# A change to a kernel

A Trainium2 kernel in raw Bass. Each change is traced through the code before it is run; then its result is given, and at the end why.

## The inputs

From the reference program:

~~~python
kernel_name = 'mk_gnn_preln_d2_gnn_r16_51bd5f'
~~~

The reference program's inputs, by name, type and shape:

~~~text
x: float32 [6250, 128]
src: int32 [100000]
dst: int32 [100000]
L0_gnn_Wl1: float32 [128, 384]
L0_gnn_bl1: float32 [384]
L0_gnn_Wr1: float32 [128, 384]
L0_gnn_br1: float32 [384]
L0_gnn_att1: float32 [3, 128]
L0_gnn_bc1: float32 [384]
L0_gnn_g1: float32 [128]
L0_gnn_be1: float32 [128]
L0_gnn_Wl2: float32 [128, 384]
L0_gnn_bl2: float32 [384]
L0_gnn_Wr2: float32 [128, 384]
L0_gnn_br2: float32 [384]
L0_gnn_att2: float32 [3, 128]
L0_gnn_bc2: float32 [384]
L0_gnn_g2: float32 [128]
L0_gnn_be2: float32 [128]
L0_gnn_W1: float32 [384, 128]
L0_gnn_b1: float32 [128]
L0_gnn_W2: float32 [768, 128]
L0_gnn_b2: float32 [128]
L1_gnn_qTrans: float32 [128, 128]
L1_gnn_kTrans: float32 [128, 128]
L1_gnn_vTrans: float32 [128, 128]
L1_gnn_ln_scale: float32 [128]
L1_gnn_ln_bias: float32 [128]
~~~

## The kernel

This version passes the check below. Parts that the changes do not touch are left out, as marked.

~~~python
from contextlib import ExitStack
import concourse.bass as bass
from concourse import mybir
F32 = mybir.dt.float32
BF16 = mybir.dt.bfloat16
F16 = mybir.dt.float16
I32 = mybir.dt.int32
ALU = mybir.AluOpType
ACT = mybir.ActivationFunctionType
AX_X = mybir.AxisListType.X
PE, DVE = mybir.EngineType.PE, mybir.EngineType.DVE
ds = bass.ds
P = 128
N, D = 6250, 128
E = 100000
H = 3
HD = H * D
DW = D + 2
HE = H * DW
NB = -(-N // P)
NPAD = NB * P
TAIL = N - (NB - 1) * P
EC = 125
COLS = E // EC
CU = 8
RROWS = COLS // CU
DEEP = 16
# ... lines 28 to 33 left out
G = 4
GS = 2
GROUPS = -(-((E + N + NB * (GS * P - 1)) // (GS * P)) // 16) * 16
T_DST = GROUPS * GS
CT = 16
CG = CT // GS
CROW = CT + 1
CR = H * CROW
SPARE = NB * HE
MIDDLE = T_DST * P // 2
T_SRC = -(-((E + NB * (P - 1)) // P) // (2 * G)) * 2 * G
# ... lines 45 to 47 left out
LH = 8
KV = 2 * D
VW = D + LH
# ... lines 51 to 54 left out
class Order:
    def __init__(self, eng, sem):
        self.eng, self.sem, self.n = eng, sem, 0
    def __call__(self, ins):
        ins.then_inc(self.sem, 1)
        self.n += 1
        self.eng.wait_ge(self.sem, self.n)
        return self.n
def later(g, n=1):
    return not isinstance(g, int) or g >= n
def reused(j):
    return later(j)
def snapped(eng, value):
    return value if isinstance(value, int) else eng.snap(value)
def pipeline(eng, groups, stages, unroll=2, number=False):
    ahead, behind = max(lead for lead, _ in stages), min(lead for lead, _ in stages)
    def at(turn, s):
# ... lines 72 to 91 left out
class Carver:
    def __init__(self, area):
        self.area, self.at = area, 0
    def __call__(self, words, dtype=F32, parts=P):
        assert self.at + words <= self.area.shape[1], (self.at, words, self.area.shape)
        v = self.area[0:parts, self.at:self.at + words]
        self.at += words
        return v if dtype == F32 else v.bitcast(dtype)
class Core:
    def __init__(self, nc, ctx):
# ... lines 102 to 104 left out
        self.node = sb("node_area", [P, NODE_W], F32)
        self.feat = sb("feat_area", [P, 2 * NPAD + WORK_W], F32)
        self.y2 = self.feat[:, 0:NPAD]
        self.hT = self.feat[:, NPAD:2 * NPAD]
        self.work = self.feat[:, 2 * NPAD:2 * NPAD + WORK_W]
# ... lines 110 to 116 left out
        self.ident = sb("ident", [P, P], F32)
# ... lines 118 to 128 left out
        self.psum = ctx.enter_context(nc.psum_tensor("bank", [P, 8 * 512], F32))
        self.bank = [self.psum[:, i * 512:(i + 1) * 512] for i in range(8)]
        def dram(name, shape, dt):
            return nc.dram_tensor(name, shape, dt, kind="Internal").ap()
# ... lines 133 to 138 left out
        self.xl = dram("xl_table", [NPAD, HE], F32)
# ... lines 140 to 143 left out
    def sem(self, name):
        s = self.nc.alloc_semaphore(name)
        self.passing.append(s)
        return s
# ... lines 148 to 152 left out
            def _(sp):
                for s in self.passing:
                    sp.sem_clear(s)
# ... lines 156 to 158 left out
def constants(k, io, by_src):
    nc = k.nc
    cut = Carver(k.node)
# ... lines 162 to 164 left out
    made, filled, order, stored = k.sem("c_iota"), k.sem("c_fill"), k.sem("c_order"), k.sem("c_stored")
    with nc.Block() as block:
        @block.gpsimd
        def _(pool):
            nc.gpsimd.iota(row_i, pattern=[[1, P]], base=0, channel_multiplier=0).then_inc(made, 1)
            nc.gpsimd.iota(part_i, pattern=[[1, 1]], base=0, channel_multiplier=1).then_inc(made, 1)
            nc.gpsimd.iota(tile_i, pattern=[[1, TG]], base=0, channel_multiplier=TG).then_inc(made, 1)
            nc.gpsimd.iota(k.node_i[:, :], pattern=[[P, NB]], base=0, channel_multiplier=1).then_inc(made, 1)
            nc.gpsimd.iota(long_i, pattern=[[1, T_SRC]], base=0, channel_multiplier=0).then_inc(made, 1)
# ... lines 174 to 191 left out
        def _(sp):
            sp.wait_ge(filled, 1)
            sp.dma_start(k.rec_d.rearrange("(p s) f -> p (s f)", p=P), fill_d).then_inc(stored, 16)
            sp.wait_ge(stored, 16)
def sort_by_dst(k, io, beside):
    nc = k.nc
    cut = Carver(k.node)
    HALF = CU // 2
    raw = {"src": cut(CU * EC, I32, RROWS), "dst": cut(CU * EC, I32, RROWS)}
    rows = {"src": cut(CU * EC, F32, RROWS), "dst": cut(CU * EC, F32, RROWS)}
    lo_i = cut(CU * EC, I32, RROWS)
    lo_b = cut(CU * P // 2, F16, RROWS)
    key = {"src": cut(COLS, F32, EC), "dst": cut(COLS, F32, EC)}
    key_i = cut(COLS, I32, EC)
    part_i = cut(COLS, I32, EC)
    lo, hi = cut(COLS // 2, BF16, EC), cut(COLS // 2, BF16, EC)
    cnt4, cnt, start = cut(HALF * NB), cut(NB), cut(NB)
    table0 = cut(HALF * NB)
    tot_i, tiles_f, tend, tbase = cut(NB, I32), cut(NB), cut(NB), cut(NB)
    self_pos = cut(NB, I32)
    self_rec = cut(2 * NB, I32).rearrange("p (b f) -> p b f", f=2)
    blk_f, blk_i = cut(TG), cut(TG, I32)
    junk = cut(NB)
    W = HALF * NB
    oh_lo = [cut(HALF * P // 2, BF16).rearrange("p (u m) -> p u m", u=HALF) for _ in range(2)]
    oh_hi = [cut(W // 2, BF16, EC) for _ in range(2)]
    hi3 = [v.rearrange("p (u m) -> p u m", u=HALF) for v in oh_hi]
    lo_bc = [cut(HALF * P, F16) for _ in range(HALF)]
# ... lines 220 to 225 left out
    records = Records(k, beside.pay)
    pos_d = records.pos
    def one_hot_rows(out, part, col, width):
        shape = [EC, HALF, width]
        return nc.vector.tensor_tensor(out, k.iota_b[0:EC, 0:width].unsqueeze(1).to_broadcast(shape),
                                       part[:, ds(col, HALF)].unsqueeze(2).to_broadcast(shape), ALU.is_equal)
    loaded, order, lo_ready = k.sem("k_loaded"), k.sem("k_order"), k.sem("k_lo_ready")
    rows_ready, turned, stored, keys_done = k.sem("k_rows"), k.sem("k_turned"), k.sem("k_stored"), k.sem("k_copied")
    with nc.Block() as block:
        @block.sync
        def _(sp):
            for name in ("dst", "src"):
                sp.dma_start(raw[name], io[name].rearrange("(r e) -> r e", r=RROWS)).then_inc(loaded, 16)
            sp.wait_ge(lo_ready, 1)
            sp.dma_start(k.lo_edge.rearrange("(r e) -> r e", r=RROWS), lo_b).then_inc(stored, 16)
            sp.wait_ge(stored, 16)
        @block.vector
        def _(dve):
            do = Order(dve, order)
            dve.wait_ge(loaded, 32)
            nc.vector.tensor_copy(rows["dst"], raw["dst"]).then_inc(rows_ready, 1)
            nc.vector.tensor_copy(rows["src"], raw["src"]).then_inc(rows_ready, 1)
# ... lines 248 to 251 left out
            for n, name in enumerate(("dst", "src")):
                for half in range(2):
                    dve.wait_ge(turned, 2 * n + half + 1)
# ... lines 255 to 265 left out
        def _(pe):
            for n, name in enumerate(("dst", "src")):
                pe.wait_ge(rows_ready, n + 1)
                for half in range(2):
                    for g in range(4):
                        c = (4 * half + g) * EC
                        last = nc.tensor.transpose(k.bank[2 * n + half][0:EC, g * RROWS:(g + 1) * RROWS],
                                                   rows[name][:, c:c + EC], k.ident[0:RROWS, 0:RROWS])
                    last.then_inc(turned, 1)
# ... lines 275 to 281 left out
        def _(dve):
            nc.vector.memset(cnt4[:, NB:W], 0.0)
            nc.vector.tensor_copy(cnt4[:, 0:NB], k.valid[:, :]).then_inc(blank, 1)
            with dve.Fori(0, halves // HU) as i:
                for n in range(HU):
                    s = n % 2
                    dve.wait_ge(oh_free[s], HU // 2 * i + n // 2 + 1)
                    c = HU * HALF * i + n * HALF
                    one_hot_rows(oh_lo[s][0:EC], lo, c, P)
                    one_hot_rows(hi3[s], hi, c, NB).then_inc(oh_ready[s], 1)
        @block.scalar
        def _(act):
            beside.count(act)
# ... lines 295 to 308 left out
    order, cnt_ready, summed = k.sem("t_order"), k.sem("t_cnt"), k.sem("t_summed")
    blk_ready, stored, scattered = k.sem("t_blk"), k.sem("t_stored"), k.gather_sem("t_scat")
    with nc.Block() as block:
# ... lines 312 to 340 left out
        def _(pe):
            pe.wait_ge(cnt_ready, 1)
            nc.tensor.matmul(k.bank[1][:, 0:NB], k.ones[:, :], cnt, start=True, stop=True)
            nc.tensor.matmul(k.bank[2][:, 0:NB], k.upper[:, :], cnt, start=True, stop=True).then_inc(summed, 1)
        @block.sync
        def _(sp):
            sp.wait_ge(blk_ready, 1)
            sp.dma_start(k.block_d.rearrange("(p g) -> p g", p=P), blk_i).then_inc(stored, 16)
            sp.wait_ge(stored, 16)
    bc_ready = [k.sem(f"r_bc{s}") for s in range(HALF)]
    names = ("init", "coarse", "fine", "onehotT", "onehot", "flipped", "lo_rows", "matched", "earlier", "updated", "looked",
             "multiplied", "ranked")
    (inited, coarse_set, fine_set, ohT_ready, hi_set, flipped, lo_set, matched, earlier_set, updated, looked, multiplied,
     ranked) = (k.sem(f"r_{n}") for n in names)
    run = k.bank[3][:, 0:W]
    look = [k.bank[4 + n][:, 0:W] for n in range(2)]
# ... lines 357 to 362 stand in the diff
        def _(sp):
            def load_keys(j, s):
                if s % 2:
                    return
                h = R * j + s
                if reused(j):
                    sp.wait_ge(ohT_ready, h - R + 2)
                sp.dma_start(lo_bc[s // 2], k.lo_edge[ds(h * (HALF * P), 2 * HALF * P)].partition_broadcast(P)
                             ).then_inc(bc_ready[s // 2], 16)
# ... lines 372 to 377 stand in the diff
                h = R * j + s
                if later(h):
                    act.wait_ge(updated, h)
# ... lines 381 to 384 left out
                nc.scalar.copy(coarse[s % 2], run).then_inc(coarse_set, 1)
            def keep_rows(j, s):
# ... lines 387 to 390 left out
                nc.scalar.copy(oh_lo[s % 2].rearrange("p u m -> p (u m)"), flip[s % 2]).then_inc(lo_set, 1)
            def mark_earlier(j, s):
                h = R * j + s
                act.wait_ge(matched, h + 1)
                if later(h, 2):
                    act.wait_ge(looked, h - 1)
                nc.scalar.activation(earlier[s % 2], match[s % 2], ACT.Relu).then_inc(earlier_set, 1)
# ... lines 398 to 403 stand in the diff
            def flip_keys(j, s):
                h = R * j + s
                pe.wait_ge(ohT_ready, h + 1)
# ... lines 407 to 447 left out
                    last = nc.tensor.matmul(look[s % 2][:, u * NB:(u + 1) * NB], earlier[s % 2][0:EC, u * P:(u + 1) * P],
                                            hi3[s % 2][:, u, :], start=False, stop=True, skip_group_check=True)
                last.then_inc(looked, 1)
# ... lines 451 to 456 stand in the diff
                h = R * j + s
                if later(h, 2):
                    dve.wait_ge(looked, h - 1)
# ... lines 460 to 474 left out
            def read_table(j, s):
# ... lines 476 to 479 left out
                nc.vector.tensor_tensor(prod[s % 2], look[s % 2][0:EC, :], oh_hi[s % 2], ALU.mult).then_inc(multiplied, 1)
            def slots(j, s):
                h = R * j + s
                dve.wait_ge(multiplied, h + 1)
                with nc.allow_low_precision(reason="a slot is a whole number below 2**24"):
                    nc.vector.tensor_reduce(pos_d[:, ds(HALF * h, HALF)], prod[s % 2].rearrange("p (u m) -> p u m", u=HALF),
                                            AX_X, ALU.add).then_inc(ranked, 1)
# ... lines 487 to 492 stand in the diff
                n = P if b < NB - 1 else TAIL
                pool.indirect_dma_start(k.rec_d, bass.IndirectOffsetOnAxis(ap=self_pos[0:n, b:b + 1], axis=0),
                                        self_rec[0:n, b, :], None).then_inc(scattered, 16)
            records.write(pool, ranked)
            pool.wait_ge(scattered, 16 * NB)
class Records:
    def __init__(self, k, pay):
        self.k, self.pay = k, pay
        self.pos = k.gather_col[0:EC, 0:COLS]
        self.written = [k.gather_sem(f"r_written{s}") for s in range(DEEP)]
    def write(self, pool, ranked):
        k = self.k
        for c in range(COLS):
            n, turn = c % DEEP, c // DEEP
# ... lines 507 to 509 left out
            if turn:
                pool.wait_ge(self.written[n], 16 * turn)
                pool.nop(nofuse=True)
            pool.indirect_dma_start(k.rec_d, bass.IndirectOffsetOnAxis(ap=self.pos[:, c:c + 1], axis=0),
                                    self.pay[:, c, :], None).then_inc(self.written[n], 16)
        for n in range(DEEP):
            pool.wait_ge(self.written[n], 16 * (COLS // DEEP))
def block_tiles(k, do, total, tot_i, tiles_f, tend, tbase, blk_f, blk_i, junk, whole=1):
# ... lines 518 to 529 left out
class SortBySrc:
    def __init__(self, k):
        self.k = k
        cut = Carver(k.feat)
        self.key_i, self.hi = cut(COLS, I32, EC), cut(COLS, F32, EC)
        self.away = [cut(COLS, F32, EC) for _ in range(2)]
        self.oh = [cut(COLS, F32, EC) for _ in range(2)]
        self.rank = cut(COLS, F32, EC)
        self.term = [cut(COLS, F32, EC) for _ in range(2)]
# ... lines 539 to 545 stand in the diff
        self.piece = [cut(COLS, F32, EC) for _ in range(2)]
        self.to_tile = [cut(T_SRC // 2, F16, EC) for _ in range(MOVE)]
        self.to_lane = [cut(P, F16, EC) for _ in range(MOVE)]
        self.at_lane = [cut(P // 2, F16, EC) for _ in range(MOVE)]
        names = ("order", "away", "counted", "summed", "blk", "stored", "based", "oh", "term", "kept")
        (self.order, self.away_ready, self.counted, self.summed, self.blk_ready, self.stored, self.based, self.oh_ready,
         self.term_ready, self.kept) = (k.sem(f"s_{n}") for n in names)
        self.halves = [slice(0, COLS // 2), slice(COLS // 2, COLS)]
        self.total = [k.bank[0][0:EC, 0:COLS // 2], k.bank[1][0:EC, 0:COLS // 2]]
# ... lines 555 to 559 left out
    def one_hot(self, act, n, b, out, **sums):
        nc, k, away = self.k.nc, self.k, self.away[n % 2]
        nc.scalar.activation(away, self.hi, ACT.Abs, scale=-1.0, bias=k.iota_f[0:EC, b:b + 1]).then_inc(self.away_ready, 1)
        act.wait_ge(self.away_ready, n + 1)
        return nc.scalar.activation(out, away, ACT.Relu, scale=-1.0, bias=k.ones[0:EC, 0:1], **sums)
# ... lines 565 to 569 left out
    def on_scalar(self, act):
        for b in range(NB):
            if b >= 2:
                act.wait_ge(self.term_ready, b - 1)
                act.wait_ge(self.oh_ready, b - 1)
            else:
                act.wait_ge(self.counted, NB)
            self.one_hot(act, NB + b, b, self.oh[b % 2]).then_inc(self.oh_ready, 1)
    def on_vector(self, dve):
        k, nc, rank = self.k, self.k.nc, self.rank
        do = Order(dve, self.order)
# ... lines 581 to 584 left out
        do(nc.vector.scalar_tensor_tensor(out=self.first, in0=self.tbase[0:EC, :], scalar=float(P),
                                          in1=k.bank[2][0:EC, NB:2 * NB], op0=ALU.mult, op1=ALU.add))
# ... lines 587 to 598 left out
    def on_tensor(self, pe):
# ... lines 600 to 610 left out
    def on_sync(self, sp):
        k = self.k
        sp.wait_ge(self.blk_ready, 1)
        sp.dma_start(k.block_s.rearrange("(p g) -> p g", p=P), self.blk_i).then_inc(self.stored, 16)
        sp.wait_ge(self.stored, 16)
    def permute(self):
# ... lines 617 to 619 left out
        cut = Carver(k.node)
        zero = cut(half // 2, F16, EC)
        low_f, high_f, both = cut(T_SRC), cut(T_SRC), cut(T_SRC, I32)
        low_i, rows = cut(T_SRC, I32), [cut(P // 2, BF16) for _ in range(-(-T_SRC // P))]
# ... lines 624 to 627 left out
        def on_vector(dve):
# ... lines 629 to 642 left out
            def shape(j, s, c):
# ... lines 644 to 674 left out
        def on_tensor(pe):
# ... lines 676 to 696 left out
        def on_scalar(act):
# ... lines 698 to 706 left out
        def on_sync(sp):
            sp.dma_start(row_i, k.block_s.rearrange("(o t) -> o t", o=1)).then_inc(loaded, 16)
            for n, row in enumerate(rows):
                t = min(P, T_SRC - n * P)
                sp.wait_ge(rows_set, n + 1)
                sp.dma_start(k.lo_slot_src[n * P * P:(n * P + t) * P].rearrange("(t m) -> t m", m=P), row[0:t, :]
                             ).then_inc(stored, 16)
            sp.wait_ge(stored, 16 * len(rows))
        return on_vector, on_scalar, on_tensor, on_sync
def slot_tables(k, rec, block_dram, gathered, key, tag):
    nc = k.nc
    cut = Carver(k.wide)
# ... lines 719 to 728 left out
    of_group, moves, stay, at = cut(GROUPS, F32, 1), cut(GROUPS, F32, 1), cut(GROUPS, F32, 1), cut(GROUPS, F32, 1)
    loaded, order, rows_ready, turned = (k.sem(f"l{tag}_loaded"), k.sem(f"l{tag}_order"), k.sem(f"l{tag}_rows"),
                                         k.sem(f"l{tag}_turned"))
    lo_ready, stored, edges_set = k.sem(f"l{tag}_lo"), k.sem(f"l{tag}_stored"), k.sem(f"l{tag}_edges")
    stay_set, spread, gates_set = k.sem(f"l{tag}_stay"), k.sem(f"l{tag}_spread"), k.sem(f"l{tag}_gates")
    rec_rows = rec.rearrange("(p s) f -> p s f", p=P)
    with nc.Block() as block:
# ... lines 736 to 806 left out
        def _(pe):
            pe.wait_ge(rows_ready, 1)
            for n, rows in enumerate((node_f, lo_f)):
                for half, (g0, g1) in enumerate(((0, 4), (4, TG))):
# ... lines 811 to 813 left out
                    last.then_inc(turned, 1)
# ... lines 815 to 823 left out
def key_rows(k, out, lo_col, tile, n):
    shape = [P, n, P]
    return k.nc.vector.tensor_tensor(out.rearrange("p (u m) -> p u m", u=n), k.iota_f[:, :].unsqueeze(1).to_broadcast(shape),
                                     lo_col[:, ds(tile, n)].unsqueeze(2).to_broadcast(shape), ALU.is_equal)
def load_nodes(sp, x, area, loaded):
    whole = (NB - 1) * P
    sp.dma_start(area[:, 0:(NB - 1) * D].rearrange("p (b d) -> p b d", d=D),
                 x[0:whole, :].rearrange("(b p) d -> p b d", p=P)).then_inc(loaded, 16)
    sp.dma_start(area[0:TAIL, (NB - 1) * D:NB * D], x[whole:N, :]).then_inc(loaded, 16)
def center(k, do, dve, x, xc, square, mean, rstd, eps, sq_ready, squared, var_ready, rooted):
# ... lines 834 to 836 left out
    do(nc.vector.tensor_reduce(mean, x3, AX_X, ALU.add))
    do(nc.vector.tensor_scalar(mean, mean, 1.0 / D, None, ALU.mult))
    nc.vector.tensor_tensor(xc3, x3, mean.unsqueeze(2).to_broadcast([P, NB, D]), ALU.subtract).then_inc(sq_ready, 1)
    dve.wait_ge(squared, 1)
    do(nc.vector.tensor_reduce(rstd, square.rearrange("p (b d) -> p b d", d=D), AX_X, ALU.add))
    nc.vector.tensor_scalar(rstd, rstd, 1.0 / D, eps, ALU.mult, ALU.add).then_inc(var_ready, 1)
    dve.wait_ge(rooted, 1)
    do(nc.vector.reciprocal(rstd, rstd))
# ... lines 845 to 851 stand in the diff
    stage = [cut(P) for _ in range(2)]
    names = ("loaded", "order", "sq_ready", "squared", "var", "rooted", "ready", "cleared")
    loaded, order, sq_ready, squared, var_ready, rooted, ready, cleared = (k.sem(f"n{tag}_{n}") for n in names)
# ... lines 855 to 902 stand in the diff
    bias = [cut(local_w) for _ in bias_rows]
    stage = [cut(P) for _ in range(2)]
    out = [cut(gather_w) for _ in range(2)]
    att_bc = cut(HD) if att is not None else None
    loaded, order, weights_set = k.sem(f"w{tag}_loaded"), k.sem(f"w{tag}_order"), k.sem(f"w{tag}_weights")
    names = ("staged", "done", "copied", "kept", "stored")
# ... lines 909 to 982 stand in the diff
    V = 4
    W = GS * HE
    cut = Carver(k.wide)
    ring = cut(U * W)
    ring4 = ring.rearrange("p (t h w) -> p t h w", h=H, w=DW)
# ... lines 988 to 991 left out
    index = [cut(CT, I32) for _ in range(2)]
    att_w = cut(HE)
# ... lines 994 to 996 left out
    fwd, bwd, local, peak, shift, ex = (cut(P, F32, CR) for _ in range(6))
# ... lines 998 to 1010 left out
    index_set, lo_ready, gate_set = ([k.sem(f"a{tag}_{n}{s}") for s in range(2)] for n in ("index", "lo", "gate"))
    names = ("loaded", "order", "preset", "picked", "looked", "added", "weighed", "reduced", "placed", "weighted",
             "byvec", "summed", "acced", "fixed")
    (loaded, order, preset, picked, looked, added, weighed, reduced, placed, weighted, byvec, summed, acced,
     fixed) = (k.sem(f"a{tag}_{n}") for n in names)
    names = ("turned", "scanned", "endsT", "seq", "carried", "carryT", "m1", "dropped", "m2", "shifted", "exped", "back",
             "weights", "faded", "lane", "dimmed")
    (turned, scanned, endsT, seq_set, carried, carryT, m1_set, dropped, m2_set, shifted, exped, back, weights, faded,
     lane_set, dimmed) = (k.sem(f"a{tag}_{n}") for n in names)
    def chunk(j, s):
        return 2 * j + s // CG
    with nc.Block() as block:
        @block.gpsimd
        def _(pool):
            def gather(j, s):
# ... lines 1026 to 1030 left out
                for u in range(GS):
                    at = s * W + u * HE
# ... lines 1033 to 1038 left out
        def _(sp):
# ... lines 1040 to 1059 left out
            def load_gates(j, s):
# ... lines 1061 to 1066 left out
                for h in range(H):
                    sp.dma_start(gate[n][h * CROW:h * CROW + CT, :], k.gates[ds(chunk(j, s) * CT, CT), :]
                                 ).then_inc(gate_set[n], 16)
                    for d in range(2):
                        at = d * CR + h * CROW + 1 - d
# ... lines 1072 to 1075 left out
        def _(pe):
# ... lines 1077 to 1090 left out
            def sums(j, s):
# ... lines 1092 to 1097 left out
                for u in range(GS):
                    at = s * W + u * HE
# ... lines 1100 to 1102 left out
            def turn(j, s):
                if s % CG != CG - 1:
                    return
                c = chunk(j, s)
                pe.wait_ge(reduced, U * j + s + 1)
                if later(c):
                    pe.wait_ge(shifted, c)
                pe.nop(nofuse=True)
                nc.tensor.transpose(rows_in, score[s // CG], k.ident[:, :]).then_inc(turned, 1)
# ... lines 1112 to 1137 left out
        def _(act):
# ... lines 1139 to 1155 left out
            def reduce(j, s):
# ... lines 1157 to 1164 left out
                for u in range(GS):
                    for h in range(H):
                        at = z[s % V][:, u * HE + h * DW:u * HE + (h + 1) * DW]
                        to = h * CROW + s % CG * GS + u
# ... lines 1169 to 1172 left out
        def _(dve):
# ... lines 1174 to 1222 left out
            def weight(j, s):
# ... lines 1224 to 1226 left out
                rows = ring4[:, s * GS:(s + 1) * GS, H - 1, :]
# ... lines 1228 to 1230 left out
            def add_up(j, s):
# ... lines 1232 to 1238 left out
                to = into[(s - 3) % 4]
# ... lines 1240 to 1309 left out
            def spread_weights(j, s):
# ... lines 1311 to 1314 left out
                rows = ring4[:, n * CT:(n + 1) * CT, :, D]
# ... lines 1316 to 1328 left out
def node_layer(k, row_biases, mats, outs, tag):
    nc = k.nc
    cut = Carver(k.work)
    M = len(mats)
    bias = [cut(HD) for _ in row_biases]
# ... lines 1334 to 1336 left out
    rows = [cut(HD) for _ in range(2)]
    turned_rows = [cut(HD) for _ in range(2)]
    loaded, order = k.sem(f"m{tag}_loaded"), k.sem(f"m{tag}_order")
    names = ("rows", "turned", "copied", "done", "kept")
    rows_set, turned, copied, done, kept = ([k.sem(f"m{tag}_{n}{s}") for s in range(2)] for n in names)
    col_biases = [v for _, v, _ in outs if v is not None]
    n_loads = M + len(row_biases) + len(col_biases)
    with nc.Block() as block:
        @block.sync
        def _(sp):
            for b, v in zip(bias, row_biases):
                sp.dma_start(b, v.partition_broadcast(P)).then_inc(loaded, 16)
            for m, v in enumerate(mats):
                sp.dma_start(w[:, m * HD:(m + 1) * HD].rearrange("p (h n) -> p h n", h=H),
                             v.rearrange("(h p) n -> p h n", p=P)).then_inc(loaded, 16)
            load_cols(nc, sp, col, col_biases, loaded)
        @block.tensor
        def _(pe):
            pe.wait_ge(loaded, 16 * n_loads)
            def turn(j, s):
                pe.wait_ge(rows_set[s], j + 1)
                if reused(j):
                    pe.wait_ge(copied[s], j)
                for h in range(H):
                    last = nc.tensor.transpose(k.bank[s][:, h * P:(h + 1) * P], rows[s][:, h * P:(h + 1) * P], k.ident[:, :])
                last.then_inc(turned[s], 1)
            def products(j, s):
                pe.wait_ge(copied[s], j + 1)
                if reused(j):
                    pe.wait_ge(kept[s], j)
                for m in range(M):
                    for h in range(H):
                        last = nc.tensor.matmul(k.bank[2 + s][:, m * P:(m + 1) * P], w[:, (m * H + h) * P:(m * H + h + 1) * P],
                                                turned_rows[s][:, h * P:(h + 1) * P], start=(h == 0), stop=(h == H - 1))
                last.then_inc(done[s], 1)
            pipeline(pe, NB, [(1, turn), (0, products)])
        @block.scalar
        def _(act):
            def copy(j, s):
                act.wait_ge(turned[s], j + 1)
                if reused(j):
                    act.wait_ge(done[s], j)
                nc.scalar.copy(turned_rows[s], k.bank[s][:, 0:HD]).then_inc(copied[s], 1)
            pipeline(act, NB, [(0, copy)])
        @block.vector
        def _(dve):
# ... lines 1383 to 1398 left out
            def keep(j, s):
                dve.wait_ge(done[s], j + 1)
                c = 0
                for m, (area, v, adds) in enumerate(outs):
                    to = area[:, ds((2 * j + s) * P, P)]
# ... lines 1404 to 1409 left out
                last.then_inc(kept[s], 1)
            pipeline(dve, NB, [(2, biased), (0, keep)])
def batch_norm(k, y, gamma, beta, scale, shift, tag):
    nc = k.nc
    cut = Carver(k.work[:, 0:400])
# ... lines 1415 to 1417 left out
    loaded, order, rooted, var_set = (k.sem(f"v{tag}_{n}") for n in ("loaded", "order", "rooted", "var"))
    with nc.Block() as block:
        @block.sync
        def _(sp):
            load_cols(nc, sp, cols, (gamma, beta), loaded)
        @block.scalar
        def _(act):
            act.wait_ge(var_set, 1)
            nc.scalar.activation(scale, scale, ACT.Sqrt).then_inc(rooted, 1)
        @block.vector
        def _(dve):
            do = Order(dve, order)
# ... lines 1430 to 1433 left out
            nc.vector.tensor_scalar(scale, agg[:, 1:2], 1e-5, None, ALU.add).then_inc(var_set, 1)
            dve.wait_ge(rooted, 1)
            do(nc.vector.reciprocal(scale, scale))
            dve.wait_ge(loaded, 32)
# ... lines 1438 to 1450 stand in the diff
    with nc.Block() as block:
        @block.scalar
        def _(act):
            nc.scalar.activation(k.hT, k.hT, ACT.Relu, bias=shift, scale=scale).then_inc(done, 1)
            act.wait_ge(done, 1)
def residual_rows(k, io, scale, shift):
    nc = k.nc
    cut = Carver(k.work)
    stage = [cut(P) for _ in range(2)]
    xr = k.hT
    loaded, cleared = k.sem("e_loaded"), k.sem("e_cleared")
    staged, turned, kept = ([k.sem(f"e_{n}{s}") for s in range(2)] for n in ("staged", "turned", "kept"))
    with nc.Block() as block:
        @block.sync
        def _(sp):
            sp.wait_ge(cleared, 1)
            load_nodes(sp, io["x"], xr, loaded)
        @block.scalar
        def _(act):
            def relu(j, s):
                if reused(j):
                    act.wait_ge(turned[s], j)
                nc.scalar.activation(stage[s], k.y2[:, ds((2 * j + s) * P, P)], ACT.Relu, bias=shift,
                                     scale=scale).then_inc(staged[s], 1)
            pipeline(act, NB, [(0, relu)])
        @block.tensor
        def _(pe):
            def turn(j, s):
                pe.wait_ge(staged[s], j + 1)
                if reused(j):
                    pe.wait_ge(kept[s], j)
                nc.tensor.transpose(k.bank[s][:, 0:P], stage[s], k.ident[:, :]).then_inc(turned[s], 1)
            pipeline(pe, NB, [(0, turn)])
        @block.vector
        def _(dve):
            nc.vector.memset(xr[:, (NB - 1) * D:NB * D], 0.0).then_inc(cleared, 1)
            dve.wait_ge(loaded, 32)
            def add(j, s):
                at = ds((2 * j + s) * P, P)
                dve.wait_ge(turned[s], j + 1)
                nc.vector.tensor_tensor(k.y2[:, at], k.bank[s][:, 0:P], xr[:, at], ALU.add).then_inc(kept[s], 1)
            pipeline(dve, NB, [(0, add)])
def edge_attention(k, q_area, acc):
# ... lines 1494 to 1496 left out
    cut = Carver(k.wide)
# ... lines 1498 to 1502 left out
    att = [cut(G * LH) for _ in range(2)]
# ... lines 1504 to 1509 left out
    cleared, picked, looked, multiplied, att_set, clipped, exped, weighed, summed, added = (k.sem(f"f_{n}") for n in names)
    with nc.Block() as block:
# ... lines 1512 to 1524 left out
        def _(sp):
            def load(j, s):
# ... lines 1527 to 1557 left out
        def _(act):
            def weights(j, s):
                g = U * j + s
                act.wait_ge(clipped, g + 1)
                if later(g, 2):
                    act.wait_ge(summed, G * g - G)
                nc.scalar.activation(w4[s % 2][:, :, D:VW], att[s % 2].rearrange("p (u h) -> p u h", u=G),
                                     ACT.Exp).then_inc(exped, 1)
            pipeline(act, groups, [(0, weights)], U)
        @block.vector
        def _(dve):
# ... lines 1569 to 1610 left out
            def add(u):
                def fn(j, s, g):
# ... lines 1613 to 1615 left out
                    to = acc[:, ds(columns[u], VW)]
# ... lines 1617 to 1620 left out
def finish(k, io, acc, h, x, scratch, square):
    nc = k.nc
    cut = Carver(k.work)
    mean, rstd, recip = cut(NB), cut(NB), cut(NB * LH)
    gain, bias = cut(D), cut(D)
    names = ("loaded", "order", "sq_ready", "squared", "var", "rooted", "ready", "stored")
    loaded, order, sq_ready, squared, var_ready, rooted, ready, stored = (k.sem(f"z_{n}") for n in names)
    acc3 = acc.rearrange("p (b w) -> p b w", w=VW)
    rows = scratch
    rows3 = rows.rearrange("p (b d) -> p b d", d=D)
    with nc.Block() as block:
        @block.sync
        def _(sp):
            sp.dma_start(gain, io["L1_gnn_ln_scale"].partition_broadcast(P)).then_inc(loaded, 16)
            sp.dma_start(bias, io["L1_gnn_ln_bias"].partition_broadcast(P)).then_inc(loaded, 16)
            sp.wait_ge(ready, 1)
            whole = (NB - 1) * P
            sp.dma_start(io["out"][0:whole, :].rearrange("(b p) d -> p b d", p=P),
                         rows[:, 0:(NB - 1) * D].rearrange("p (b d) -> p b d", d=D)).then_inc(stored, 16)
            sp.dma_start(io["out"][whole:N, :], rows[0:TAIL, (NB - 1) * D:NB * D]).then_inc(stored, 16)
            sp.wait_ge(stored, 32)
        @block.scalar
        def _(act):
            act.wait_ge(sq_ready, 1)
            nc.scalar.activation(square, rows, ACT.Square).then_inc(squared, 1)
            act.wait_ge(var_ready, 1)
            nc.scalar.activation(rstd, rstd, ACT.Sqrt).then_inc(rooted, 1)
        @block.vector
        def _(dve):
# ... lines 1650 to 1653 left out
            do(nc.vector.tensor_tensor(rows3.rearrange("p b (h d) -> p b h d", h=LH),
                                       acc3[:, :, 0:D].rearrange("p b (h d) -> p b h d", h=LH),
                                       r3.unsqueeze(3).to_broadcast([P, NB, LH, D // LH]), ALU.mult))
            do(nc.vector.tensor_tensor(rows, rows, h, ALU.add))
            center(k, do, dve, rows, rows, square, mean, rstd, 1e-6, sq_ready, squared, var_ready, rooted)
            do(scale_rows(k, rows, rstd))
            dve.wait_ge(loaded, 32)
            do(nc.vector.tensor_tensor(rows3, rows3, gain.unsqueeze(1).to_broadcast([P, NB, D]), ALU.mult))
            do(nc.vector.tensor_tensor(rows3, rows3, bias.unsqueeze(1).to_broadcast([P, NB, D]), ALU.add))
            nc.vector.tensor_tensor(rows, rows, x, ALU.add).then_inc(ready, 1)
def program(nc, io):
    with ExitStack() as ctx:
        k = Core(nc, ctx)
        g = {n: io[f"L0_gnn_{n}"] for n in ("bl1", "bc1", "g1", "be1", "bl2", "bc2", "g2", "be2", "W1", "b1", "W2", "b2")}
        scale = ctx.enter_context(nc.sbuf_tensor("bn_scale", [P, 1], F32))
        shift = ctx.enter_context(nc.sbuf_tensor("bn_shift", [P, 1], F32))
# ... lines 1670 to 1676 stand in the diff
        batch_norm(k, k.hT, g["g1"], g["be1"], scale[:, :], shift[:, :], "1")
        relu_in_place(k, scale[:, 0:1], shift[:, 0:1], "1")
        k.recycle()
        gat_layer(k, io, 2)
        node_layer(k, (g["bl2"], g["bc2"]), (g["W2"][0:HD, :],), ((k.y2, None, True),), "2")
        batch_norm(k, k.y2, g["g2"], g["be2"], scale[:, :], shift[:, :], "2")
        residual_rows(k, io, scale[:, 0:1], shift[:, 0:1])
        k.recycle()
        q_area, acc, h = k.node[:, 0:NPAD], k.node[:, NPAD:NPAD + NB * VW], k.node[:, NPAD + NB * VW:2 * NPAD + NB * VW]
        norm_to_features(k, k.y2, h, q_area, None, "3")
        node_tables(k, (io["L1_gnn_kTrans"], io["L1_gnn_vTrans"]), (io["L1_gnn_qTrans"],), KV, D, k.kv, q_area, (), None, "3")
        edge_attention(k, q_area, acc)
        finish(k, io, acc, h, k.y2, q_area, k.hT)
# ... lines 1690 to 1692 left out
def kernel(**inputs):
# ... lines 1694 to 1697 left out
    arrays, io = {}, {}
    for name in _INS:
        a = np.ascontiguousarray(inputs[name])
        arrays[f"in_{name}"] = a
        io[name] = nc.dram_tensor(f"in_{name}", a.shape, mybir.dt.from_np(a.dtype), kind="ExternalInput").ap()
    io["out"] = nc.dram_tensor("out_0", (N, D), F32, kind="ExternalOutput").ap()
# ... lines 1704 to 1706 left out
~~~

## The check

Each version is built for the chip and then run in the instruction-level simulator with its race detector on. The run must end, and the outputs must be finite and agree with the reference within bounds. A version can fail by a data race, a semaphore race, a deadlock, NaN or inf, wrong values, a read of memory that it has not written, or a refusal by the build. The simulator fills memory that was never written with NaN and refuses most reads of bytes that still belong to an earlier tile.

## Change 1, to the kernel above

~~~diff
--- before.py
+++ after.py
@@ -357,6 +357,10 @@
     match = [k.bank[6 + n][:, 0:HALF * P] for n in range(2)]
     flip = [k.bank[n][:, 0:HALF * P] for n in range(2)]
     move_on_vector, move_on_scalar, move_on_tensor, move_on_sync = beside.permute()
+    norm_on_sync, norm_on_scalar, norm_on_tensor, norm_on_vector = norm_parts(
+        k, k.y2, k.node[:, 0:NPAD], k.node[:, NPAD:2 * NPAD], io["x"], "0")
+    table_on_sync, table_on_scalar, table_on_tensor, table_on_vector = table_parts(*layer_tables(k, io, 1))
+    sorted_src = k.sem("r_sorted")
     R = CU
     with nc.Block() as block:
         @block.sync
@@ -372,6 +376,9 @@
             pipeline(sp, halves, [(0, load_keys)], R)
             beside.on_sync(sp)
             move_on_sync(sp)
+            sp.sem_inc(sorted_src, 1)
+            norm_on_sync(sp)
+            table_on_sync(sp)
         @block.scalar
         def _(act):
             def round_table(j, s):
@@ -398,6 +405,8 @@
             pipeline(act, halves, [(0, round_table), (1, keep_rows), (1, mark_earlier)], R)
             beside.on_scalar(act)
             move_on_scalar(act)
+            norm_on_scalar(act)
+            table_on_scalar(act)
         @block.tensor
         def _(pe):
             nc.tensor.matmul(run, k.ident[:, :], table0, start=True, stop=True).then_inc(inited, 1)
@@ -451,6 +460,8 @@
             pipeline(pe, halves, [(1, flip_keys), (1, match_keys), (0, keep_clock), (0, update), (0, look_up), (0, count_earlier)], R)
             beside.on_tensor(pe)
             move_on_tensor(pe)
+            norm_on_tensor(pe)
+            table_on_tensor(pe)
         @block.vector
         def _(dve):
             def high_rows(j, s):
@@ -487,6 +498,9 @@
             pipeline(dve, halves, [(0, split_table), (-1, read_table), (2, key_columns), (-1, slots), (1, high_rows)], R)
             beside.on_vector(dve)
             move_on_vector(dve)
+            dve.wait_ge(sorted_src, 1)
+            norm_on_vector(dve)
+            table_on_vector(dve)
         @block.gpsimd
         def _(pool):
             for b in range(NB):
@@ -539,7 +553,7 @@
         self.lane, self.first = cut(NB, F32, EC), cut(NB, F32, EC)
         self.tot_i, self.tiles_f, self.tend, self.tbase = cut(NB, I32), cut(NB), cut(NB), cut(NB)
         self.blk_f, self.blk_i, self.junk = cut(TG), cut(TG, I32), cut(NB)
-        self.pay = cut(2 * COLS, I32, EC).rearrange("p (c f) -> p c f", f=2)
+        self.pay = k.feat[0:EC, -2 * COLS:].bitcast(I32).rearrange("p (c f) -> p c f", f=2)
         self.iota = cut(T_SRC // 2, F16, EC)
         self.pos_i, self.part_i, self.dst_i = cut(COLS, I32, EC), cut(COLS, I32, EC), cut(COLS, I32, EC)
         self.lane_f, self.tile_f = cut(COLS, F32, EC), cut(COLS, F32, EC)
@@ -845,7 +859,7 @@
 def scale_rows(k, rows, by):
     rows3 = rows.rearrange("p (b d) -> p b d", d=D)
     return k.nc.vector.tensor_tensor(rows3, rows3, by.unsqueeze(2).to_broadcast([P, NB, D]), ALU.mult)
-def norm_to_features(k, x, rows, scratch, load, tag):
+def norm_parts(k, x, rows, scratch, load, tag):
     nc = k.nc
     cut = Carver(k.work)
     mean, rstd = cut(NB), cut(NB)
@@ -855,48 +869,51 @@
     staged = [k.sem(f"n{tag}_staged{s}") for s in range(2)]
     turned = [k.sem(f"n{tag}_turned{s}") for s in range(2)]
     kept = [k.sem(f"n{tag}_kept{s}") for s in range(2)]
-    with nc.Block() as block:
+    def on_sync(sp):
         if load is not None:
-            @block.sync
-            def _(sp):
-                sp.wait_ge(cleared, 1)
-                load_nodes(sp, load, x, loaded)
-        @block.scalar
-        def _(act):
-            act.wait_ge(sq_ready, 1)
-            nc.scalar.activation(scratch, rows, ACT.Square).then_inc(squared, 1)
-            act.wait_ge(var_ready, 1)
-            nc.scalar.activation(rstd, rstd, ACT.Sqrt).then_inc(rooted, 1)
-            act.wait_ge(ready, 1)
-            def relu(j, s):
-                if reused(j):
-                    act.wait_ge(turned[s], j)
-                nc.scalar.activation(stage[s], rows[:, ds((2 * j + s) * P, P)], ACT.Relu).then_inc(staged[s], 1)
-            pipeline(act, NB, [(0, relu)])
-        @block.tensor
-        def _(pe):
-            def turn(j, s):
-                pe.wait_ge(staged[s], j + 1)
-                if reused(j):
-                    pe.wait_ge(kept[s], j)
-                nc.tensor.transpose(k.bank[s][:, 0:P], stage[s], k.ident[:, :]).then_inc(turned[s], 1)
-            pipeline(pe, NB, [(0, turn)])
-        @block.vector
-        def _(dve):
-            do = Order(dve, order)
-            if load is not None:
-                nc.vector.memset(x[:, (NB - 1) * D:NB * D], 0.0).then_inc(cleared, 1)
-                dve.wait_ge(loaded, 32)
-            center(k, do, dve, x, rows, scratch, mean, rstd, 1e-5, sq_ready, squared, var_ready, rooted)
-            scale_rows(k, rows, rstd).then_inc(ready, 1)
-            def keep(j, s):
-                dve.wait_ge(turned[s], j + 1)
-                nc.vector.tensor_copy(k.hT[:, ds((2 * j + s) * P, P)], k.bank[s][:, 0:P]).then_inc(kept[s], 1)
-            pipeline(dve, NB, [(0, keep)])
-            do(nc.vector.tensor_scalar(rows, rows, 0.0, None, ALU.max)) if load is None else None
+            sp.wait_ge(cleared, 1)
+            load_nodes(sp, load, x, loaded)
+    def on_scalar(act):
+        act.wait_ge(sq_ready, 1)
+        nc.scalar.activation(scratch, rows, ACT.Square).then_inc(squared, 1)
+        act.wait_ge(var_ready, 1)
+        nc.scalar.activation(rstd, rstd, ACT.Sqrt).then_inc(rooted, 1)
+        act.wait_ge(ready, 1)
+        def relu(j, s):
+            if reused(j):
+                act.wait_ge(turned[s], j)
+            nc.scalar.activation(stage[s], rows[:, ds((2 * j + s) * P, P)], ACT.Relu).then_inc(staged[s], 1)
+        pipeline(act, NB, [(0, relu)])
+    def on_tensor(pe):
+        def turn(j, s):
+            pe.wait_ge(staged[s], j + 1)
+            if reused(j):
+                pe.wait_ge(kept[s], j)
+            nc.tensor.transpose(k.bank[s][:, 0:P], stage[s], k.ident[:, :]).then_inc(turned[s], 1)
+        pipeline(pe, NB, [(0, turn)])
+    def on_vector(dve):
+        do = Order(dve, order)
+        if load is not None:
+            nc.vector.memset(x[:, (NB - 1) * D:NB * D], 0.0).then_inc(cleared, 1)
+            dve.wait_ge(loaded, 32)
+        center(k, do, dve, x, rows, scratch, mean, rstd, 1e-5, sq_ready, squared, var_ready, rooted)
+        scale_rows(k, rows, rstd).then_inc(ready, 1)
+        def keep(j, s):
+            dve.wait_ge(turned[s], j + 1)
+            nc.vector.tensor_copy(k.hT[:, ds((2 * j + s) * P, P)], k.bank[s][:, 0:P]).then_inc(kept[s], 1)
+        pipeline(dve, NB, [(0, keep)])
+        do(nc.vector.tensor_scalar(rows, rows, 0.0, None, ALU.max)) if load is None else None
+    return on_sync, on_scalar, on_tensor, on_vector
+def norm_to_features(k, x, rows, scratch, load, tag):
+    on_sync, on_scalar, on_tensor, on_vector = norm_parts(k, x, rows, scratch, load, tag)
+    with k.nc.Block() as block:
+        block.sync(on_sync)
+        block.scalar(on_scalar)
+        block.tensor(on_tensor)
+        block.vector(on_vector)
 def by_head(v):
     return v.rearrange("p (h w) -> p h w", h=H)
-def node_tables(k, gathered_w, local_ws, gather_w, local_w, table, local, bias_rows, att, tag):
+def table_parts(k, gathered_w, local_ws, gather_w, local_w, table, local, bias_rows, att, tag):
     nc = k.nc
     cut = Carver(k.work)
     w = cut(gather_w + local_w)
@@ -909,74 +926,77 @@
     staged, done, copied, kept, stored = ([k.sem(f"w{tag}_{n}{s}") for s in range(2)] for n in names)
     table3 = table.rearrange("(b p) d -> b p d", p=P)
     n_loads = len(gathered_w) + len(local_ws) + len(bias_rows) + (att is not None)
-    with nc.Block() as block:
-        @block.sync
-        def _(sp):
-            for at, group in ((0, gathered_w), (gather_w, local_ws)):
-                for v in group:
-                    if att is None:
-                        sp.dma_start(w[:, at:at + v.shape[1]], v).then_inc(loaded, 16)
-                    else:
-                        sp.dma_start(by_head(w[:, at:at + HE])[:, :, 0:D], v.rearrange("p (h d) -> p h d", h=H)
-                                     ).then_inc(loaded, 16)
-                    at += v.shape[1]
-            for b, v in zip(bias, bias_rows):
-                sp.dma_start(by_head(b)[:, :, 0:D], v.partition_broadcast(P).rearrange("p (h d) -> p h d", h=H)
-                             ).then_inc(loaded, 16)
-            if att is not None:
-                sp.dma_start(att_bc, att.rearrange("h d -> (h d)").partition_broadcast(P)).then_inc(loaded, 16)
-            def store(j, s):
-                sp.wait_ge(copied[s], j + 1)
-                sp.dma_start(table3[ds(2 * j + s, 1), :, :].rearrange("o p d -> (o p) d"), out[s]).then_inc(stored[s], 16)
-            pipeline(sp, NB, [(0, store)])
-            for s in range(2):
-                sp.wait_ge(stored[s], 16 * ((NB + 1 - s) // 2))
-        @block.tensor
-        def _(pe):
-            pe.wait_ge(weights_set, 1)
-            def products(j, s):
-                pe.wait_ge(staged[s], j + 1)
-                if reused(j):
-                    pe.wait_ge(copied[s], j)
-                    pe.wait_ge(kept[s], j)
-                nc.tensor.matmul(k.bank[s][:, 0:gather_w], stage[s], w[:, 0:gather_w], start=True, stop=True)
-                nc.tensor.matmul(k.bank[2 + s][:, 0:local_w], stage[s], w[:, gather_w:gather_w + local_w],
-                                 start=True, stop=True).then_inc(done[s], 1)
-            pipeline(pe, NB, [(0, products)])
-        @block.scalar
-        def _(act):
-            def take(j, s):
-                if reused(j):
-                    act.wait_ge(done[s], j)
-                nc.scalar.copy(stage[s], k.hT[:, ds((2 * j + s) * P, P)]).then_inc(staged[s], 1)
-            def copy(j, s):
-                act.wait_ge(done[s], j + 1)
-                if reused(j):
-                    act.wait_ge(stored[s], 16 * j)
-                nc.scalar.copy(out[s], k.bank[s][:, 0:gather_w]).then_inc(copied[s], 1)
-            pipeline(act, NB, [(1, take), (0, copy)])
-        @block.vector
-        def _(dve):
-            do = Order(dve, order)
-            dve.wait_ge(loaded, 16 * n_loads)
+    def on_sync(sp):
+        for at, group in ((0, gathered_w), (gather_w, local_ws)):
+            for v in group:
+                if att is None:
+                    sp.dma_start(w[:, at:at + v.shape[1]], v).then_inc(loaded, 16)
+                else:
+                    sp.dma_start(by_head(w[:, at:at + HE])[:, :, 0:D], v.rearrange("p (h d) -> p h d", h=H)
+                                 ).then_inc(loaded, 16)
+                at += v.shape[1]
+        for b, v in zip(bias, bias_rows):
+            sp.dma_start(by_head(b)[:, :, 0:D], v.partition_broadcast(P).rearrange("p (h d) -> p h d", h=H)
+                         ).then_inc(loaded, 16)
+        if att is not None:
+            sp.dma_start(att_bc, att.rearrange("h d -> (h d)").partition_broadcast(P)).then_inc(loaded, 16)
+        def store(j, s):
+            sp.wait_ge(copied[s], j + 1)
+            sp.dma_start(table3[ds(2 * j + s, 1), :, :].rearrange("o p d -> (o p) d"), out[s]).then_inc(stored[s], 16)
+        pipeline(sp, NB, [(0, store)])
+        for s in range(2):
+            sp.wait_ge(stored[s], 16 * ((NB + 1 - s) // 2))
+    def on_tensor(pe):
+        pe.wait_ge(weights_set, 1)
+        def products(j, s):
+            pe.wait_ge(staged[s], j + 1)
+            if reused(j):
+                pe.wait_ge(copied[s], j)
+                pe.wait_ge(kept[s], j)
+            nc.tensor.matmul(k.bank[s][:, 0:gather_w], stage[s], w[:, 0:gather_w], start=True, stop=True)
+            nc.tensor.matmul(k.bank[2 + s][:, 0:local_w], stage[s], w[:, gather_w:gather_w + local_w],
+                             start=True, stop=True).then_inc(done[s], 1)
+        pipeline(pe, NB, [(0, products)])
+    def on_scalar(act):
+        def take(j, s):
+            if reused(j):
+                act.wait_ge(done[s], j)
+            nc.scalar.copy(stage[s], k.hT[:, ds((2 * j + s) * P, P)]).then_inc(staged[s], 1)
+        def copy(j, s):
+            act.wait_ge(done[s], j + 1)
+            if reused(j):
+                act.wait_ge(stored[s], 16 * j)
+            nc.scalar.copy(out[s], k.bank[s][:, 0:gather_w]).then_inc(copied[s], 1)
+        pipeline(act, NB, [(1, take), (0, copy)])
+    def on_vector(dve):
+        do = Order(dve, order)
+        dve.wait_ge(loaded, 16 * n_loads)
+        if bias_rows:
+            do(nc.vector.tensor_tensor(by_head(bias[0])[:, :, 0:D], by_head(bias[0])[:, :, 0:D],
+                                       by_head(bias[1])[:, :, 0:D], ALU.add))
+        if att is not None:
+            by_att = out[0][:, 0:HD].rearrange("p (h d) -> p h d", h=H)
+            for v in (by_head(w[:, 0:HE]), by_head(w[:, HE:2 * HE]), by_head(bias[0])):
+                do(nc.vector.tensor_tensor(by_att, v[:, :, 0:D], att_bc.rearrange("p (h d) -> p h d", h=H), ALU.mult))
+                do(nc.vector.tensor_reduce(v[:, :, D], by_att, AX_X, ALU.add))
+                do(nc.vector.tensor_scalar(v[:, :, D + 1], v[:, :, D], -1.0, None, ALU.mult))
+        dve.sem_inc(weights_set, 1)
+        def keep(j, s):
+            dve.wait_ge(done[s], j + 1)
+            to = local[:, ds((2 * j + s) * local_w, local_w)]
             if bias_rows:
-                do(nc.vector.tensor_tensor(by_head(bias[0])[:, :, 0:D], by_head(bias[0])[:, :, 0:D],
-                                           by_head(bias[1])[:, :, 0:D], ALU.add))
-            if att is not None:
-                by_att = out[0][:, 0:HD].rearrange("p (h d) -> p h d", h=H)
-                for v in (by_head(w[:, 0:HE]), by_head(w[:, HE:2 * HE]), by_head(bias[0])):
-                    do(nc.vector.tensor_tensor(by_att, v[:, :, 0:D], att_bc.rearrange("p (h d) -> p h d", h=H), ALU.mult))
-                    do(nc.vector.tensor_reduce(v[:, :, D], by_att, AX_X, ALU.add))
-                    do(nc.vector.tensor_scalar(v[:, :, D + 1], v[:, :, D], -1.0, None, ALU.mult))
-            dve.sem_inc(weights_set, 1)
-            def keep(j, s):
-                dve.wait_ge(done[s], j + 1)
-                to = local[:, ds((2 * j + s) * local_w, local_w)]
-                if bias_rows:
-                    nc.vector.tensor_tensor(to, k.bank[2 + s][:, 0:local_w], bias[0], ALU.add).then_inc(kept[s], 1)
-                else:
-                    nc.vector.tensor_copy(to, k.bank[2 + s][:, 0:local_w]).then_inc(kept[s], 1)
-            pipeline(dve, NB, [(0, keep)])
+                nc.vector.tensor_tensor(to, k.bank[2 + s][:, 0:local_w], bias[0], ALU.add).then_inc(kept[s], 1)
+            else:
+                nc.vector.tensor_copy(to, k.bank[2 + s][:, 0:local_w]).then_inc(kept[s], 1)
+        pipeline(dve, NB, [(0, keep)])
+    return on_sync, on_scalar, on_tensor, on_vector
+def node_tables(k, *parts):
+    on_sync, on_scalar, on_tensor, on_vector = table_parts(k, *parts)
+    with k.nc.Block() as block:
+        block.sync(on_sync)
+        block.scalar(on_scalar)
+        block.tensor(on_tensor)
+        block.vector(on_vector)
 def gat_edges(k, att, tag):
     nc = k.nc
     groups, U = GROUPS, 2 * CG
@@ -1438,13 +1458,18 @@
             do(nc.vector.tensor_tensor(scale, scale, cols[:, 0:1], ALU.mult))
             do(nc.vector.tensor_tensor(shift, agg[:, 0:1], scale, ALU.mult))
             do(nc.vector.tensor_tensor(shift, cols[:, 1:2], shift, ALU.subtract))
+def layer_weights(io, n):
+    return {m: io[f"L0_gnn_{m}{n}"] for m in ("Wl", "Wr", "bl", "br", "att")}
+def layer_tables(k, io, n):
+    w = layer_weights(io, n)
+    return k, (w["Wl"],), (w["Wr"],), HE, HE, k.xl, k.node, (w["bl"], w["br"]), w["att"], f"{n}"
 def gat_layer(k, io, n):
-    w = {m: io[f"L0_gnn_{m}{n}"] for m in ("Wl", "Wr", "bl", "br", "att")}
-    node_tables(k, (w["Wl"],), (w["Wr"],), HE, HE, k.xl, k.node, (w["bl"], w["br"]), w["att"], f"{n}")
     if n == 1:
         slot_tables(k, k.rec_d, k.block_d, 0, 1, "d")
         k.recycle()
-    gat_edges(k, w["att"], n)
+    else:
+        node_tables(*layer_tables(k, io, n))
+    gat_edges(k, layer_weights(io, n)["att"], n)
 def relu_in_place(k, scale, shift, tag):
     nc = k.nc
     done = k.sem(f"u{tag}_done")
@@ -1670,7 +1695,6 @@
         by_src = SortBySrc(k)
         constants(k, io, by_src)
         sort_by_dst(k, io, by_src)
-        norm_to_features(k, k.y2, k.node[:, 0:NPAD], k.node[:, NPAD:2 * NPAD], io["x"], "0")
         gat_layer(k, io, 1)
         node_layer(k, (g["bl1"], g["bc1"]), (g["W1"], g["W2"][HD:2 * HD, :]),
                    ((k.hT, g["b1"], False), (k.y2, g["b2"], False)), "1")
~~~

### Trace

1. The diff, hunk by hunk.
- Hunk 1 (line 357): builds `norm_parts(...)` on y2 and the first two NPAD-wide pieces of `k.node`, builds `table_parts(*layer_tables(k, io, 1))`, and adds the semaphore `sorted_src`.
- Sync hunk: after `move_on_sync(sp)` it adds `sp.sem_inc(sorted_src, 1)`, `norm_on_sync(sp)`, `table_on_sync(sp)`.
- Scalar and tensor hunks: append the norm and table parts after the move.
- Vector hunk: `dve.wait_ge(sorted_src, 1)`, then norm, then table.
- `SortBySrc`: `pay` moves from the Carver to the last 1600 words of `k.feat`.
- `norm_to_features` and `node_tables` split into `*_parts` functions plus a Block wrapper; the instructions inside are unchanged.
- `gat_layer`: layer 1 no longer calls `node_tables`; layer 2 does.
- `program`: the `norm_to_features(..., "0")` call goes.

2. Sizes. N = 6250, so NB = 49 and NPAD = 6272. D = 128, DW = 130, HE = 390, HD = 384, COLS = 800. `k.feat` holds y2 in words 0 to 6271, hT in 6272 to 12543, then `k.work`. WORK_W is on a line left out.

3. `pay`. Can the remaining `SortBySrc` cuts run into it? The Carver asserts `self.at + words <= self.area.shape[1]`. The old total included the 1600 words of `pay` and fitted, so the new total ends at least 1600 words below the end, exactly where `pay` begins. The cuts and `pay` are disjoint. Whether the table's cuts in `k.work` reach `pay` depends on WORK_W. They are w 780, two biases 780, stage 256, out 780 and att_bc 384, or 2980 words, so 4580 would be needed. WORK_W is not printed and this stays open.

4. Semaphore supply and names. Norm "0" and table "1" were already allocated before the first `k.recycle()`, which follows `slot_tables`. Only `r_sorted` is new. `sem_inc` on an engine already appears as `dve.sem_inc(weights_set, 1)`. The wrappers pass plain functions to `block.sync` and the others, which is what the decorator does.

5. Waits that went with the removed block boundary. Before, `norm_to_features` ran as a whole Block, and `node_tables` was another Block after it. Now each engine goes straight from norm to table, so every shared byte needs another order, such as a chain of semaphores.

6. First shared bytes: hT. ACT `take` reads `k.hT` and DVE `keep` of norm writes it. Is block 0 ordered? The last relus on each slot waited `turned[s]`; PE's turn had waited `kept[s]`, so the early blocks are covered transitively. For the last blocks, `take` has `act.wait_ge(done[s], j)`; `done` follows products, which follow `pe.wait_ge(weights_set, 1)`. DVE increments `weights_set` after all norm keeps and after its `Order` chain. With j = 23 or 24 for blocks 46 to 48, that wait is active. The hT reads are therefore ordered.

7. Next shared bytes: `k.node`. Norm's `rows` are node words 0 to 6271, and the table's `keep` writes `local[:, ds(..., local_w)]` there from word 0. DVE waits `done[s]`, which needs ACT's `staged` from `take`, which comes after ACT's relu reads; those relus were also consumed through `turned`. This closes with `dve.wait_ge(done[s], j + 1)`.

8. Next shared bytes: `k.work`. `norm_parts` has `cut = Carver(k.work)`, then `mean, rstd = cut(NB), cut(NB)`, then the two stages of 128. So mean is words 0 to 48, rstd 49 to 97, stage 98 to 353. `table_parts` also has `cut = Carver(k.work)`, a fresh carver from word 0, then `w = cut(gather_w + local_w)`, which is words 0 to 779. The two sets lie over each other.

9. Who writes `w`, and when? SP. Running it: `norm_on_sync` does `sp.wait_ge(cleared, 1)` and then `load_nodes`, which issues two DMAs and returns without waiting. `table_on_sync` follows at once. Its first DMA targets `by_head(w[:, at:at + HE])[:, :, 0:D]` with at = 0, so head 0 fills words 0 to 127, head 1 words 130 to 257, head 2 words 260 to 387. That covers all of mean, all of rstd and most of both stages.

10. Does anything hold those DMAs back until norm finishes? SP's waits in order are `cleared` 1, then none until `store` waits `copied[s]`. `cleared` is incremented by DVE's memset, the first norm instruction. DVE then waits `loaded` 32 of the norm semaphore for x and only afterwards runs `do(nc.vector.tensor_reduce(mean, x3, AX_X, ALU.add))`. So the weight DMA and DVE's writes and reads of mean have no order in either direction.

11. Could queue order help? The Trainium skill's DMA page says two DMAs through the same engine are not ordered, and that the available ordering is the completion semaphore. The table's `loaded` is waited on only by DVE, after the whole norm. Nothing makes norm's DVE or ACT accesses precede the weight write, and nothing waits for that write before mean is reduced.

12. The same overlap on ACT: `nc.scalar.activation(stage[s], rows[...], ACT.Relu)` writes words 98 to 353 while the Wl DMA writes 98 to 127 and 130 onward. This is a second unordered pair on the same bytes. If the DMA landed late, the statistics would also be wrong values.

13. Remaining place: Pool. `self_pos` and `self_rec` are carved from `k.node`. Adding the cuts in front gives about word 10198 to 10345, inside norm's scratch (6272 to 12543). Pool's 49 scatters read them, and their printed wait, `pool.wait_ge(scattered, 16 * NB)`, is at the end of Pool's own stream. ACT writes scratch with `ACT.Square` after `sq_ready`. `sorted_src` comes from SP and says nothing of Pool. No printed line orders this pair, a further suspect, though the scatters are issued early and hidden lines might wait.

14. Weighing. No cycle of waits appears: DVE needs `sorted_src`, which SP posts before waiting for `cleared`. The build has no printed reason to refuse. The overlap of `w` with mean, rstd and stage in `k.work` is certain from printed carvers, and the unguarded weight DMA meets it on every schedule. The Pool scatter against scratch is the weaker companion. The forecast is a data race reported between the weight load and norm's use of `k.work`, ahead of any comparison of values.

Verdict before the run: it fails with a data race (chance of passing: 4 in 100).

### Result

The version failed with a data race.

~~~text
RaceCondition: Single-core race (core 0)
WRITE(feat_area) without proper synchronization with prior op WRITE(feat_area) that updates w1_loaded to 16, but this WRITE only waited on w1_loaded >= 0. The prior op is SDMA packets on HWDGE queue of SP (qSPDynamicHW) engines 0,1,2,3,4,5,6,7,8,9,10,11,12,13,14,15 (#116 on engine 0).
Prior Instruction I-770 :  SP DMACopy out=[dt.float32@feat_area_set+12544:[[26744, 128], [130, 3], [1, 128]]] in=[dt.float32@in_L0_gnn_Wl1_set:[[128, 384], [1, 1], [1, 128]]] queue=qSPDynamicHW mode=Copy oob_is_err=True cce_op=AluOpType.bypass single_packet=False ant_dge_precooked=False  update:S[w1_loaded]+=16
Current Instruction I-3952 : DVE TensorReduce wait:S[n0_loaded]>=32 out=[dt.float32@feat_area_set+12544:[[26744, 128], [1, 49]]] in=[dt.float32@feat_area_set:[[26744, 128], [128, 49], [1, 128]]] op=AluOpType.add axis=AxisListType.X  update:S[n0_order]++1
~~~

## Trying a fix

Steps 8 to 11 found it: I-770 loads the layer's weights at `feat_area` word 12544, where I-3952 reduces into `mean`; the reducer waits `n0_loaded`, not `w1_loaded`. Separate words suffice. Step 13's unordered scatter reads also need `scattered` before `norm_on_vector`.

~~~diff
--- before.py
+++ after.py
@@ -500,4 +500,5 @@
             move_on_vector(dve)
             dve.wait_ge(sorted_src, 1)
+            dve.wait_ge(scattered, 16 * NB)
             norm_on_vector(dve)
             table_on_vector(dve)
@@ -862,5 +863,5 @@
 def norm_parts(k, x, rows, scratch, load, tag):
     nc = k.nc
-    cut = Carver(k.work)
+    cut = Carver(k.work[:, 4096:])
     mean, rstd = cut(NB), cut(NB)
     stage = [cut(P) for _ in range(2)]
~~~

The message's row of 26744 words leaves 14200 for `k.work`. The table takes words 0 to 2979, the norm 4096 to 4449, and `pay` starts at 12600, so all three are apart. The added wait needs only scatters Pool issues first, so it closes no cycle. The main risk is an unordered last reader in the left-out lines of `permute`, whose areas the norm reuses; the x load raised no report before this message. Chance of passing: 77 in 100.

The patched version passed the check.

The patched version passed; it was not run on a chip. Moving the norm's carver to word 4096 of `k.work` cures the reported overlap and keeps the early weight load beside the norm. The wait on `scattered` orders step 13's pair, but no run tested it alone. It gives up the overlap of the norm with any of the 49 scatters still in flight; placing `self_pos` and `self_rec` outside `k.node` would keep it.

## Why change 1 failed

The rule comes from the code and the message: a write and any other access of the same bytes need an order between them. Between a DMA and a compute engine, as here, a semaphore chain can give it, or a block boundary where the compute comes first. Before the change, separate `nc.Block()`s kept the norm's use of `k.work` ahead of the table's.

A chip could be harmed in either order: an early load loses weight words to the means, and one that lands during the norm overwrites statistics or staged rows (not run on a chip).

The trace in hindsight. Steps 8 to 10 decided it, and they hold: two carvers from word 0, and SP with no wait between `cleared` and the weight loads.

The result settles step 3, which rested on the unprinted WORK_W: 26744 - 12544 = 14200 words, well above the 4580 needed. The ACT overlap in step 12 is real in the code but is not the pair reported.

Step 13's recount gives `self_pos` and `self_rec` words 10198 to 10344 of `k.node`, inside the norm's scratch. That doubt is likely sound, but it leaned on the absence of a printed wait. The patched version adds that wait along with the main repair, so its pass does not show whether the wait was needed.

To carry over. When two phases that ran in separate blocks are merged into one, list every scratch area that each carves from the same base, and either give the two phases separate words or find the chain of semaphores that orders the second phase's first accesses, its early loads among them, after the first phase's last use.
